# Reworked tail of the raw Bass DLRM kernel: smaller gather units in the last group, per-sample pair products for its second half, and a finer split of the PSUM evacuation between VectorE and ScalarE

A Trainium2 kernel in raw Bass, reviewed for correctness before it was run.

## The reference

~~~python
import numpy as np
import jax
import jax.numpy as jnp
def _softmax(x, axis=-1):
    return jax.nn.softmax(x, axis=axis)
def _gelu(x):
    return jax.nn.gelu(x, approximate=True)
def _silu(x):
    return jax.nn.silu(x)
def _sigmoid(x):
    return jax.nn.sigmoid(x)
def _layernorm(x, axis=-1, eps=1e-05):
    m = jnp.mean(x, axis=axis, keepdims=True)
    v = jnp.var(x, axis=axis, keepdims=True)
    return (x - m) / jnp.sqrt(v + eps)
def _scatter_add(tgt, idx, src, axis=0):
    return tgt.at[idx].add(src)
def _segment_sum(src, seg, n):
    return jax.ops.segment_sum(src, seg, n)
kernel_name = 'mk_rec_standalone_d1_rec_r8_c63112'
def setup_inputs(seed: int=0):
    np.random.seed(seed)
    _w = jnp.asarray
    def _rec_inputs():
        import jax
        import jax.numpy as jnp
        _rk = jax.random.key(seed)
        r_dense_x = 8.7408e-05 + 1.0001 * jax.random.normal(jax.random.fold_in(_rk, 1), (512, 13), jnp.float32)
        r_sparse_x = jnp.stack([jax.random.randint(jax.random.fold_in(jax.random.fold_in(_rk, 2), 0), (512,), 2, 12500, jnp.int32), jax.random.randint(jax.random.fold_in(jax.random.fold_in(_rk, 2), 1), (512,), 1, 99999, jnp.int32), jax.random.randint(jax.random.fold_in(jax.random.fold_in(_rk, 2), 2), (512,), 0, 12500, jnp.int32), jax.random.randint(jax.random.fold_in(jax.random.fold_in(_rk, 2), 3), (512,), 0, 12500, jnp.int32), jax.random.randint(jax.random.fold_in(jax.random.fold_in(_rk, 2), 4), (512,), 10, 99997, jnp.int32), jax.random.randint(jax.random.fold_in(jax.random.fold_in(_rk, 2), 5), (512,), 0, 99993, jnp.int32), jax.random.randint(jax.random.fold_in(jax.random.fold_in(_rk, 2), 6), (512,), 2, 99999, jnp.int32), jax.random.randint(jax.random.fold_in(jax.random.fold_in(_rk, 2), 7), (512,), 1, 99995, jnp.int32), jax.random.randint(jax.random.fold_in(jax.random.fold_in(_rk, 2), 8), (512,), 0, 12500, jnp.int32), jax.random.randint(jax.random.fold_in(jax.random.fold_in(_rk, 2), 9), (512,), 2, 99999, jnp.int32), jax.random.randint(jax.random.fold_in(jax.random.fold_in(_rk, 2), 10), (512,), 0, 99999, jnp.int32), jax.random.randint(jax.random.fold_in(jax.random.fold_in(_rk, 2), 11), (512,), 6, 99999, jnp.int32), jax.random.randint(jax.random.fold_in(jax.random.fold_in(_rk, 2), 12), (512,), 0, 99999, jnp.int32), jax.random.randint(jax.random.fold_in(jax.random.fold_in(_rk, 2), 13), (512,), 3, 99996, jnp.int32), jax.random.randint(jax.random.fold_in(jax.random.fold_in(_rk, 2), 14), (512,), 0, 99999, jnp.int32), jax.random.randint(jax.random.fold_in(jax.random.fold_in(_rk, 2), 15), (512,), 3, 99997, jnp.int32), jax.random.randint(jax.random.fold_in(jax.random.fold_in(_rk, 2), 16), (512,), 0, 99999, jnp.int32), jax.random.randint(jax.random.fold_in(jax.random.fold_in(_rk, 2), 17), (512,), 0, 99998, jnp.int32), jax.random.randint(jax.random.fold_in(jax.random.fold_in(_rk, 2), 18), (512,), 10, 99997, jnp.int32), jax.random.randint(jax.random.fold_in(jax.random.fold_in(_rk, 2), 19), (512,), 0, 99999, jnp.int32), jax.random.randint(jax.random.fold_in(jax.random.fold_in(_rk, 2), 20), (512,), 0, 12500, jnp.int32), jax.random.randint(jax.random.fold_in(jax.random.fold_in(_rk, 2), 21), (512,), 1, 12500, jnp.int32), jax.random.randint(jax.random.fold_in(jax.random.fold_in(_rk, 2), 22), (512,), 1, 99997, jnp.int32), jax.random.randint(jax.random.fold_in(jax.random.fold_in(_rk, 2), 23), (512,), 2, 12500, jnp.int32), jax.random.randint(jax.random.fold_in(jax.random.fold_in(_rk, 2), 24), (512,), 1, 12500, jnp.int32), jax.random.randint(jax.random.fold_in(jax.random.fold_in(_rk, 2), 25), (512,), 2, 99995, jnp.int32)], axis=1)
        return (r_dense_x, r_sparse_x)
    r_dense_x, r_sparse_x = _rec_inputs()
    def _L0_rec_setup():
        import jax, jax.numpy as jnp
        import numpy as np
        B = 4096
        NUM_SPARSE = 26
        VOCAB = 12500
        EMB = 128
        DENSE_IN = 13
        N_FIELDS = NUM_SPARSE + 1
        INTER_DIM = N_FIELDS * (N_FIELDS - 1) // 2
        TOP_IN = EMB + INTER_DIM
        key = jax.random.key(seed)
        ks = jax.random.split(key, 12)
        inp = {'dense_x': jax.random.normal(ks[0], (B, DENSE_IN), dtype=jnp.float32), 'sparse_x': jax.random.randint(ks[1], (B, NUM_SPARSE), 0, VOCAB, dtype=jnp.int64), 'emb_tables': jax.random.normal(ks[2], (NUM_SPARSE, VOCAB, EMB), dtype=jnp.float32) * 0.02, 'bw1': jax.random.normal(ks[3], (DENSE_IN, 256), dtype=jnp.float32) * 0.1, 'bb1': jnp.zeros((256,), dtype=jnp.float32), 'bw2': jax.random.normal(ks[4], (256, EMB), dtype=jnp.float32) * 0.05, 'bb2': jnp.zeros((EMB,), dtype=jnp.float32), 'tw1': jax.random.normal(ks[5], (TOP_IN, 128), dtype=jnp.float32) * 0.05, 'tb1': jnp.zeros((128,), dtype=jnp.float32), 'tw2': jax.random.normal(ks[6], (128, 64), dtype=jnp.float32) * 0.1, 'tb2': jnp.zeros((64,), dtype=jnp.float32), 'tw3': jax.random.normal(ks[7], (64, 1), dtype=jnp.float32) * 0.1, 'tb3': jnp.zeros((1,), dtype=jnp.float32)}
        return inp
    _L0_rec_all = _L0_rec_setup()
    _L0_rec_in = {k: v for k, v in _L0_rec_all.items() if k in ('emb_tables', 'bw1', 'bb1', 'bw2', 'bb2', 'tw1', 'tb1', 'tw2', 'tb2', 'tw3', 'tb3')}
    del _L0_rec_all
    return {'r_dense_x': r_dense_x, 'r_sparse_x': r_sparse_x, 'L0_rec_emb_tables': _L0_rec_in['emb_tables'], 'L0_rec_bw1': _L0_rec_in['bw1'], 'L0_rec_bb1': _L0_rec_in['bb1'], 'L0_rec_bw2': _L0_rec_in['bw2'], 'L0_rec_bb2': _L0_rec_in['bb2'], 'L0_rec_tw1': _L0_rec_in['tw1'], 'L0_rec_tb1': _L0_rec_in['tb1'], 'L0_rec_tw2': _L0_rec_in['tw2'], 'L0_rec_tb2': _L0_rec_in['tb2'], 'L0_rec_tw3': _L0_rec_in['tw3'], 'L0_rec_tb3': _L0_rec_in['tb3']}
def reference(r_dense_x, r_sparse_x, L0_rec_emb_tables, L0_rec_bw1, L0_rec_bb1, L0_rec_bw2, L0_rec_bb2, L0_rec_tw1, L0_rec_tb1, L0_rec_tw2, L0_rec_tb2, L0_rec_tw3, L0_rec_tb3):
    import jax
    import jax.numpy as jnp
    def _L0_rec_ref(dense_x, sparse_x, emb_tables, bw1, bb1, bw2, bb2, tw1, tb1, tw2, tb2, tw3, tb3):
        import jax, jax.numpy as jnp
        import numpy as np
        B = 4096
        NUM_SPARSE = 26
        VOCAB = 12500
        EMB = 128
        DENSE_IN = 13
        N_FIELDS = NUM_SPARSE + 1
        INTER_DIM = N_FIELDS * (N_FIELDS - 1) // 2
        TOP_IN = EMB + INTER_DIM
        h = jax.nn.relu(dense_x @ bw1 + bb1)
        x_bottom = jax.nn.relu(h @ bw2 + bb2)
        field_idx = jnp.arange(NUM_SPARSE)[None, :]
        sparse_embs = emb_tables[field_idx, sparse_x]
        combined = jnp.concatenate([x_bottom[:, None, :], sparse_embs], axis=1)
        interactions = jnp.einsum('bfd,bgd->bfg', combined, combined)
        rows, cols = np.triu_indices(N_FIELDS, k=1)
        x_int = interactions[:, rows, cols]
        x_final = jnp.concatenate([x_bottom, x_int], axis=-1)
        t = jax.nn.relu(x_final @ tw1 + tb1)
        t = jax.nn.relu(t @ tw2 + tb2)
        logits = t @ tw3 + tb3
        return jax.nn.sigmoid(logits)
    y = _L0_rec_ref(r_dense_x, r_sparse_x, L0_rec_emb_tables, L0_rec_bw1, L0_rec_bb1, L0_rec_bw2, L0_rec_bb2, L0_rec_tw1, L0_rec_tb1, L0_rec_tw2, L0_rec_tb2, L0_rec_tw3, L0_rec_tb3)
    return y
_drawn_inputs = setup_inputs
def setup_inputs(seed=0):
    import zlib
    import numpy as np
    out = dict(_drawn_inputs(seed))
    spreads = {'L0_rec_bb1': (0.0, 0.8),
     'L0_rec_bb2': (0.0, 0.8),
     'L0_rec_tb1': (0.0, 1.935),
     'L0_rec_tb2': (0.0, 2.0)}
    factors = {'r_dense_x': 5.77,
     'L0_rec_emb_tables': 8.0,
     'L0_rec_bw1': 4.993,
     'L0_rec_bw2': 4.877,
     'L0_rec_tw1': 4.279,
     'L0_rec_tw2': 3.216}
    for name, (base, spread) in spreads.items():
        noise = np.random.default_rng([zlib.crc32(name.encode()), seed]).standard_normal(out[name].shape)
        drawn = base * np.exp(spread * noise) if base else spread * noise
        out[name] = jnp.asarray(drawn.astype(out[name].dtype))
    for name, factor in factors.items():
        out[name] = (out[name] * factor).astype(out[name].dtype)
    return out
~~~

## The kernel before

This version passed the check below.

~~~python
import concourse.bass as bass
from concourse import mybir
from contextlib import ExitStack
from math import lcm
P = 128
BATCH = 512
SPARSE = 26
VOCAB = 12500
EMB = 128
DENSE = 13
HID = 256
T1, T2 = 128, 64
HH = HID // P
SLOT = 32
QUAD = P // SLOT
GROUP_ROWS = lcm(SPARSE, P)
GROUP_CHUNKS = GROUP_ROWS // P
GROUP = GROUP_ROWS // SPARSE
GROUPS = BATCH // GROUP
ROUNDS = GROUPS // 2
BANK = 512
UNITS = [(0, 4), (4, 7), (7, 10), (10, 13)]
LAST_UNITS = UNITS[:3] + [(10, 12), (12, 13)]
SPLIT = 4
PART = -(-SPARSE // SPLIT)
PAIR_ROWS = SLOT * SPLIT
BATCH_QUADS = 8
BANK_QUADS = 4
BATCHES = GROUP // QUAD // BATCH_QUADS
LEAD = 4
def units_of(group):
    return LAST_UNITS if group == GROUPS - 1 else UNITS
def quads_after(c1):
    return c1 * P // SPARSE // QUAD
TURN = 2 * GROUP
HEADS = [(0, TURN), (TURN, 2 * TURN), (2 * TURN, 3 * TURN), (3 * TURN, 3 * TURN + GROUP),
         (3 * TURN + GROUP, BATCH)]
def evacuation_pieces(c0, c1):
    row, end, out = c0 * P, c1 * P, []
    while row < end:
        b, f = divmod(row, SPARSE)
        if f or end - row < SPARSE:
            n = min(SPARSE - f, end - row)
            out.append((row - c0 * P, 1, b, f, n))
            row += n
        else:
            k = (end - row) // SPARSE
            out.append((row - c0 * P, k, b, 0, SPARSE))
            row += k * SPARSE
    return out
IDENT = 0
BW2 = IDENT + P
TW1X = BW2 + HH * EMB
TW2 = TW1X + T1
TW3 = TW2 + T2
BB1 = TW3 + 1
BB2 = BB1 + HH
TB1 = BB2 + 1
TB2 = TB1 + 1
TB3 = TB2 + 1
WEIGHTS = TB3 + 1
def dlrm(nc, index_base, dense_bw1, weights, pair_weights, table, out):
    fp32, i32, u32 = mybir.dt.float32, mybir.dt.int32, mybir.dt.uint32
    ALU = mybir.AluOpType
    ACT = mybir.ActivationFunctionType
    LAST = GROUPS - 1
    NU = len(UNITS)
    ctx = ExitStack()
    with ctx:
        def sb(name, shape, dt=fp32):
            return ctx.enter_context(nc.sbuf_tensor(name, shape, dt))
        def sem(name):
            return ctx.enter_context(nc.semaphore(name))
        def ps(name, banks):
            return ctx.enter_context(nc.psum_tensor(name, [P, banks * BANK], fp32))
        rows_T = [ps(f"rows_T{i}", 1) for i in range(2)]
        products = [ps(f"products{h}", BATCH_QUADS // BANK_QUADS) for h in range(BATCHES)]
        top1_ps, top2_ps = ps("top1_ps", 1), ps("top2_ps", 1)
        raw = sb("raw", [P, GROUPS * GROUP_CHUNKS + GROUP_CHUNKS], i32)
        wrap = sb("wrap", [P, GROUPS, GROUP_CHUNKS], i32)
        wrapped = sb("wrapped", [P, GROUPS, GROUP_CHUNKS], i32)
        row_index = sb("row_index", [P, GROUPS, GROUP_CHUNKS], u32)
        db = sb("db", [DENSE, BATCH + HID])
        w = sb("w", [P, WEIGHTS])
        wp = sb("wp", [PAIR_ROWS, PART, T1])
        hidden = sb("hidden", [P, HH, BATCH])
        rows = sb("rows", [P, GROUPS * GROUP_CHUNKS, EMB])
        fields = sb("fields", [EMB, BATCH, SLOT])
        pairs = sb("pairs", [PAIR_ROWS, PART, TURN])
        top1 = sb("top1", [T1, TURN])
        top2 = sb("top2", [T2, TURN])
        probs = sb("probs", [1, BATCH])
        warm = sb("warm", [1, 1])
        index_loaded, dense_loaded, weights_loaded, pair_weights_loaded, stored = map(
            sem, ["index_loaded", "dense_loaded", "weights_loaded", "pair_weights_loaded", "stored"])
        gathered = [sem(f"gathered{c}") for c in range(GROUPS * GROUP_CHUNKS)]
        wrap_done, wrapped_done = sem("wrap_done"), sem("wrapped_done")
        index_ready = sem("index_ready")
        hidden_made, hidden_ready = sem("hidden_made"), sem("hidden_ready")
        bottom_made, bottom_ready = sem("bottom_made"), sem("bottom_ready")
        cleared = sem("cleared")
        transposed = sem("transposed")
        fields_ready = sem("fields_ready")
        multiplied = sem("multiplied")
        taken_dve = [sem(f"taken_dve{h}") for h in range(BATCHES)]
        taken_act = [sem(f"taken_act{h}") for h in range(BATCHES)]
        top1_made, top1_ready = sem("top1_made"), sem("top1_ready")
        top2_made, top2_ready = sem("top2_made"), sem("top2_ready")
        logits_made, probs_ready = sem("logits_made"), sem("probs_ready")
        warmed = sem("warmed")
        def unit_number(group, u):
            return NU * group + u
        def take_pairs(copy, group, h, quadrants, b0=0, b1=BATCH_QUADS // BANK_QUADS):
            src = products[h][:, :].rearrange("p (b c) -> p b c", c=BANK)[
                :, :, 0:BANK_QUADS * QUAD * SPARSE].rearrange(
                "p b (q s g) -> p s g b q", s=QUAD, g=SPARSE)
            a = group % 2
            dst = pairs[:, :, a * GROUP:(a + 1) * GROUP].rearrange(
                "p g (h b q s) -> p h s g b q", h=BATCHES, q=BANK_QUADS, s=QUAD)
            for s in quadrants:
                for j in range(SPLIT):
                    g0, g1 = j * PART, min((j + 1) * PART, SPARSE)
                    last = copy(dst[SLOT * j:SLOT * (j + 1), h, s, 0:g1 - g0, b0:b1],
                                src[SLOT * s:SLOT * (s + 1), s, g0:g1, b0:b1])
            return last
        block = ctx.enter_context(nc.Block())
        @block.sync
        def _(sp):
            sp.dma_start(raw[:, :], index_base).then_inc(index_loaded, 16)
            sp.dma_start(w[:, :], weights).then_inc(weights_loaded, 16)
            sp.dma_start(wp[:, :, :], pair_weights).then_inc(pair_weights_loaded, 16)
            sp.wait_ge(probs_ready, len(HEADS))
            sp.dma_start(out, probs[:, :]).then_inc(stored, 16)
            sp.wait_ge(stored, 16)
        @block.gpsimd
        def _(pool):
            for c in range(GROUPS * GROUP_CHUNKS):
                group, k = divmod(c, GROUP_CHUNKS)
                if c < 2:
                    pool.wait_ge(index_ready, c + 1)
                if c >= 2 * LEAD:
                    pool.wait_ge(transposed, c - LEAD + 1)
                nc.gpsimd.indirect_dma_start(
                    rows[:, c, :], None, table,
                    bass.IndirectOffsetOnAxis(row_index[:, group, k:k + 1], 0)
                ).then_inc(gathered[c], 16)
        @block.vector
        def _(dve):
            def make_indices(i0, i1, made):
                c0, c1 = i0 * GROUP_CHUNKS, i1 * GROUP_CHUNKS
                given = raw[:, c0:c1].rearrange("p (i c) -> p i c", c=GROUP_CHUNKS)
                base = raw[:, GROUPS * GROUP_CHUNKS:].unsqueeze(1).to_broadcast([P, i1 - i0, GROUP_CHUNKS])
                nc.vector.tensor_scalar(wrap[:, i0:i1, :], given, 0.0, float(VOCAB),
                                        ALU.is_lt, ALU.mult).then_inc(wrap_done, 1)
                dve.wait_ge(wrap_done, made)
                nc.vector.scalar_tensor_tensor(wrapped[:, i0:i1, :], given, float(VOCAB - 1),
                                               wrap[:, i0:i1, :], ALU.min, ALU.add).then_inc(wrapped_done, 1)
                dve.wait_ge(wrapped_done, made)
                nc.vector.scalar_tensor_tensor(row_index[:, i0:i1, :], wrapped[:, i0:i1, :], 0.0, base,
                                               ALU.max, ALU.add).then_inc(index_ready, 1)
            dve.wait_ge(index_loaded, 16)
            make_indices(0, 1, 1)
            make_indices(1, GROUPS, 2)
            nc.vector.memset(fields[:, :, SPARSE + 1:SLOT], 0.0)
            nc.vector.memset(pairs[SLOT * (SPLIT - 1):, SPARSE - PART * (SPLIT - 1):, :],
                             0.0).then_inc(cleared, 1)
            def fields_in(group, u):
                c0, c1 = units_of(group)[u]
                v = unit_number(group, u)
                dve.wait_ge(transposed, group * GROUP_CHUNKS + c1)
                for col, n, b, f, nf in evacuation_pieces(c0, c1):
                    b += group * GROUP
                    ins = nc.vector.tensor_copy(
                        fields[:, b:b + n, 1 + f:1 + f + nf],
                        rows_T[v % 2][:, col:col + n * nf].rearrange("p (n f) -> p n f", f=nf))
                ins.then_inc(fields_ready, 1)
            def pairs_in(group, h):
                dve.wait_ge(multiplied, BATCHES * group + h + 1)
                take_pairs(nc.vector.tensor_copy, group, h, (0, 1)).then_inc(taken_dve[h], 1)
            fields_in(0, 0)
            for group in range(LAST):
                fields_in(group, 1)
                fields_in(group, 2)
                pairs_in(group, 0)
                fields_in(group, 3)
                fields_in(group + 1, 0)
                pairs_in(group, 1)
            def last_pairs_in(n, h, quadrants, b0, b1):
                dve.wait_ge(multiplied, BATCHES * LAST + n)
                take_pairs(nc.vector.tensor_copy, LAST, h, quadrants, b0, b1).then_inc(taken_dve[h], 1)
            fields_in(LAST, 1)
            fields_in(LAST, 2)
            last_pairs_in(1, 0, (0, 1), 0, 2)
            fields_in(LAST, 3)
            last_pairs_in(2, 1, (0,), 0, 1)
            fields_in(LAST, 4)
            last_pairs_in(3, 1, (0, 1), 1, 2)
        @block.scalar
        def _(act):
            act.dma_start(db[:, :], dense_bw1).then_inc(dense_loaded, 16)
            nc.scalar.activation(warm[:, :], nc.const_aps.tensor(0.0, (1, 1), fp32),
                                 ACT.Sigmoid).then_inc(warmed, 1)
            act.wait_ge(weights_loaded, 16)
            for h in range(HH):
                act.wait_ge(hidden_made, h + 1)
                nc.scalar.activation(hidden[:, h, :], rows_T[h][:, 0:BATCH], ACT.Relu,
                                     bias=w[:, BB1 + h:BB1 + h + 1]).then_inc(hidden_ready, 1)
            act.wait_ge(bottom_made, 1)
            nc.scalar.activation(fields[:, :, 0], products[0][:, 0:BATCH], ACT.Relu,
                                 bias=w[:, BB2:BB2 + 1]).then_inc(bottom_ready, 1)
            def pairs_in(group, h):
                act.wait_ge(multiplied, BATCHES * group + h + 1)
                take_pairs(nc.scalar.copy, group, h, (2, 3)).then_inc(taken_act[h], 1)
            def relu1(i):
                n = HEADS[i][1] - HEADS[i][0]
                act.wait_ge(top1_made, i + 1)
                nc.scalar.activation(top1[:, 0:n], top1_ps[:, 0:n], ACT.Relu,
                                     bias=w[:, TB1:TB1 + 1]).then_inc(top1_ready, 1)
            def relu2(i):
                n = HEADS[i][1] - HEADS[i][0]
                act.wait_ge(top2_made, i + 1)
                nc.scalar.activation(top2[:, 0:n], top2_ps[0:T2, 0:n], ACT.Relu,
                                     bias=w[0:T2, TB2:TB2 + 1]).then_inc(top2_ready, 1)
            def sigmoid(i):
                lo, hi = HEADS[i]
                act.wait_ge(logits_made, i + 1)
                nc.scalar.activation(probs[:, lo:hi], top2_ps[0:1, TURN:TURN + hi - lo],
                                     ACT.Sigmoid, bias=w[0:1, TB3:TB3 + 1]).then_inc(probs_ready, 1)
            for t in range(ROUNDS):
                if t > 0:
                    relu1(t - 1)
                    relu2(t - 1)
                pairs_in(2 * t, 0)
                if t > 0:
                    sigmoid(t - 1)
                pairs_in(2 * t, 1)
                if t < ROUNDS - 1:
                    pairs_in(2 * t + 1, 0)
                    pairs_in(2 * t + 1, 1)
            def last_pairs_in(n, h, quadrants, b0, b1):
                act.wait_ge(multiplied, BATCHES * LAST + n)
                take_pairs(nc.scalar.copy, LAST, h, quadrants, b0, b1).then_inc(taken_act[h], 1)
            relu1(3)
            last_pairs_in(1, 0, (2, 3), 0, 2)
            relu2(3)
            sigmoid(3)
            last_pairs_in(2, 1, (1, 2, 3), 0, 1)
            last_pairs_in(3, 1, (2, 3), 1, 2)
            relu1(4)
            relu2(4)
            sigmoid(4)
        @block.tensor
        def _(pe):
            pe.wait_ge(dense_loaded, 16)
            for h in range(HH):
                nc.tensor.matmul(rows_T[h][:, 0:BATCH], db[:, BATCH + h * P:BATCH + (h + 1) * P],
                                 db[:, 0:BATCH], start=True, stop=True).then_inc(hidden_made, 1)
            pe.wait_ge(weights_loaded, 16)
            for h in range(HH):
                pe.wait_ge(hidden_ready, h + 1)
                ins = nc.tensor.matmul(products[0][:, 0:BATCH], w[:, BW2 + h * EMB:BW2 + (h + 1) * EMB],
                                       hidden[:, h, :], start=(h == 0), stop=(h == HH - 1))
            ins.then_inc(bottom_made, 1)
            def keep_busy(spare, n):
                for _ in range(n):
                    nc.tensor.matmul(spare, w[:, IDENT:IDENT + P], w[:, IDENT:IDENT + P],
                                     start=True, stop=True)
            def transposes(group, u):
                c0, c1 = units_of(group)[u]
                v = unit_number(group, u)
                if v >= 2:
                    pe.wait_ge(fields_ready, v - 1)
                for k in range(c0, c1):
                    c = group * GROUP_CHUNKS + k
                    block_T = rows_T[v % 2][:, (k - c0) * P:(k - c0 + 1) * P]
                    keep_busy(block_T, 1)
                    pe.wait_ge(gathered[c], 16)
                    nc.tensor.transpose(block_T, rows[:, c, :], w[:, IDENT:IDENT + P]).then_inc(transposed, 1)
            def multiply(group, u):
                pe.wait_ge(fields_ready, unit_number(group, u) + 1)
                units = units_of(group)
                q0 = quads_after(units[u - 1][1]) if u else 0
                for q in range(q0, quads_after(units[u][1])):
                    h, at = divmod(q, BATCH_QUADS)
                    if at == 0 and group > 0:
                        pe.wait_ge(taken_dve[h], group)
                        pe.wait_ge(taken_act[h], group)
                    n = QUAD * SPARSE
                    col = at // BANK_QUADS * BANK + at % BANK_QUADS * n
                    four = fields[:, group * GROUP + q * QUAD:group * GROUP + (q + 1) * QUAD, :]
                    ins = nc.tensor.matmul(products[h][:, col:col + n], four, four[:, :, 1:1 + SPARSE],
                                           start=True, stop=True)
                    if at == BATCH_QUADS - 1 or (group, h, at) == (LAST, 1, BANK_QUADS - 1):
                        ins.then_inc(multiplied, 1)
            def layer1(i):
                lo, hi = HEADS[i]
                at = lo % TURN
                if i > 0:
                    pe.wait_ge(top1_ready, i)
                nc.tensor.matmul(top1_ps[:, 0:hi - lo], w[:, TW1X:TW1X + T1],
                                 fields[:, lo:hi, 0], start=True, stop=False)
                for h in range(BATCHES):
                    takes = hi // GROUP + (hi == BATCH and h == 1)
                    pe.wait_ge(taken_dve[h], takes)
                    pe.wait_ge(taken_act[h], takes)
                for g in range(PART):
                    ins = nc.tensor.matmul(top1_ps[:, 0:hi - lo], wp[:, g, :], pairs[:, g, at:at + hi - lo],
                                           start=False, stop=(g == PART - 1))
                ins.then_inc(top1_made, 1)
            def layer2(i):
                n = HEADS[i][1] - HEADS[i][0]
                pe.wait_ge(top1_ready, i + 1)
                if i > 0:
                    pe.wait_ge(probs_ready, i)
                nc.tensor.matmul(top2_ps[0:T2, 0:n], w[:, TW2:TW2 + T2], top1[:, 0:n],
                                 start=True, stop=True).then_inc(top2_made, 1)
            def layer3(i):
                n = HEADS[i][1] - HEADS[i][0]
                pe.wait_ge(top2_ready, i + 1)
                nc.tensor.matmul(top2_ps[0:1, TURN:TURN + n], w[0:T2, TW3:TW3 + 1], top2[:, 0:n],
                                 start=True, stop=True).then_inc(logits_made, 1)
            transposes(0, 0)
            pe.wait_ge(cleared, 1)
            pe.wait_ge(bottom_ready, 1)
            pe.wait_ge(pair_weights_loaded, 16)
            for group in range(LAST):
                head = group // 2 - 1
                trailing = group % 2 == 0 and group > 0
                transposes(group, 1)
                multiply(group, 0)
                if trailing:
                    layer1(head)
                transposes(group, 2)
                if trailing:
                    layer2(head)
                multiply(group, 1)
                transposes(group, 3)
                if trailing:
                    layer3(head)
                multiply(group, 2)
                transposes(group + 1, 0)
                multiply(group, 3)
            multiply(LAST, 0)
            transposes(LAST, 1)
            layer1(3)
            multiply(LAST, 1)
            layer2(3)
            transposes(LAST, 2)
            multiply(LAST, 2)
            layer3(3)
            transposes(LAST, 3)
            transposes(LAST, 4)
            multiply(LAST, 3)
            multiply(LAST, 4)
            keep_busy(rows_T[0][:, 0:P], 4)
            layer1(4)
            layer2(4)
            layer3(4)
def pair_weight_order():
    import numpy as np
    where = -np.ones((SPLIT, SLOT, PART), np.int64)
    rows, cols = np.triu_indices(SPARSE + 1, k=1)
    for n, (f, g) in enumerate(zip(rows, cols)):
        where[(g - 1) // PART, f, (g - 1) % PART] = EMB + n
    return where.reshape(PAIR_ROWS, PART)
def kernel(r_dense_x, r_sparse_x, L0_rec_emb_tables, L0_rec_bw1, L0_rec_bb1, L0_rec_bw2, L0_rec_bb2,
           L0_rec_tw1, L0_rec_tb1, L0_rec_tw2, L0_rec_tb2, L0_rec_tw3, L0_rec_tb3):
    import numpy as np
    import concourse.bacc as bacc
    from concourse.bass_utils import run_bass_kernel_spmd
    chunks = GROUPS * GROUP_CHUNKS
    index = np.asarray(r_sparse_x).reshape(chunks, P).T
    base = ((np.arange(GROUP_ROWS) % SPARSE) * VOCAB).astype(np.int32).reshape(GROUP_CHUNKS, P).T
    def columns(a, rows=P):
        a = np.asarray(a)
        out = np.zeros((P, a.shape[1]), a.dtype)
        out[:a.shape[0]] = a
        return out
    bw2 = np.asarray(L0_rec_bw2)
    tw1 = np.asarray(L0_rec_tw1)
    weights = np.concatenate([
        np.eye(P, dtype=np.float32), *[bw2[h * P:(h + 1) * P] for h in range(HH)], tw1[:EMB],
        np.asarray(L0_rec_tw2), columns(L0_rec_tw3), np.asarray(L0_rec_bb1).reshape(HH, P).T,
        np.asarray(L0_rec_bb2)[:, None], np.asarray(L0_rec_tb1)[:, None],
        columns(np.asarray(L0_rec_tb2)[:, None]), columns(np.asarray(L0_rec_tb3)[:, None])], axis=1)
    where = pair_weight_order()
    pair_weights = np.zeros((PAIR_ROWS, PART, T1), tw1.dtype)
    pair_weights[where >= 0] = tw1[where[where >= 0]]
    arrays = {
        "index_base": np.ascontiguousarray(np.concatenate([index, base], axis=1)),
        "dense_bw1": np.ascontiguousarray(np.concatenate([np.asarray(r_dense_x).T, np.asarray(L0_rec_bw1)], axis=1)),
        "weights": np.ascontiguousarray(weights),
        "pair_weights": pair_weights,
        "table": np.asarray(L0_rec_emb_tables).reshape(SPARSE * VOCAB, EMB),
    }
    assert weights.shape[1] == WEIGHTS
    nc = bacc.Bacc("TRN2", target_bir_lowering=False, num_devices=1)
    args = [nc.dram_tensor(n, a.shape, mybir.dt.from_np(a.dtype), kind="ExternalInput").ap()
            for n, a in arrays.items()]
    out = nc.dram_tensor("out", (1, BATCH), mybir.dt.float32, kind="ExternalOutput").ap()
    dlrm(nc, *args, out)
    got = run_bass_kernel_spmd(nc, [arrays], core_ids=[0])
    return got.results[0]["out"].reshape(BATCH, 1)
~~~

## The change

The change shortens the end of the kernel, where the last gathered chunks gate the final head. The last group's tail is cut into units of two, two, one and one chunks. The second half of that group is multiplied one sample at a time, so each sample's pair products start once its rows are transposed, without waiting for a full quad. The products go to quadrant 0 of four separate banks, and the copies into `pairs` are shared between VectorE and ScalarE by (sample slot, part) places. PE work is interleaved so that transposes, single products and the trailing head fill each other's gaps.

~~~diff
--- before.py
+++ after.py
@@ -19,9 +19,9 @@
 GROUPS = BATCH // GROUP
 ROUNDS = GROUPS // 2
 BANK = 512
 UNITS = [(0, 4), (4, 7), (7, 10), (10, 13)]
-LAST_UNITS = UNITS[:3] + [(10, 12), (12, 13)]
+LAST_UNITS = UNITS[:2] + [(7, 9), (9, 11), (11, 12), (12, 13)]
 SPLIT = 4
 PART = -(-SPARSE // SPLIT)
 PAIR_ROWS = SLOT * SPLIT
 BATCH_QUADS = 8
@@ -34,8 +34,11 @@
     return c1 * P // SPARSE // QUAD
 TURN = 2 * GROUP
 HEADS = [(0, TURN), (TURN, 2 * TURN), (2 * TURN, 3 * TURN), (3 * TURN, 3 * TURN + GROUP),
          (3 * TURN + GROUP, BATCH)]
+def samples_after(c1):
+    return c1 * P // SPARSE
+PLACES = [(s, j) for s in range(QUAD) for j in range(SPLIT)]
 def evacuation_pieces(c0, c1):
     row, end, out = c0 * P, c1 * P, []
     while row < end:
         b, f = divmod(row, SPARSE)
@@ -109,20 +112,33 @@
         logits_made, probs_ready = sem("logits_made"), sem("probs_ready")
         warmed = sem("warmed")
         def unit_number(group, u):
             return NU * group + u
-        def take_pairs(copy, group, h, quadrants, b0=0, b1=BATCH_QUADS // BANK_QUADS):
+        def take_pairs(copy, group, h, places):
             src = products[h][:, :].rearrange("p (b c) -> p b c", c=BANK)[
                 :, :, 0:BANK_QUADS * QUAD * SPARSE].rearrange(
                 "p b (q s g) -> p s g b q", s=QUAD, g=SPARSE)
             a = group % 2
             dst = pairs[:, :, a * GROUP:(a + 1) * GROUP].rearrange(
                 "p g (h b q s) -> p h s g b q", h=BATCHES, q=BANK_QUADS, s=QUAD)
-            for s in quadrants:
-                for j in range(SPLIT):
-                    g0, g1 = j * PART, min((j + 1) * PART, SPARSE)
-                    last = copy(dst[SLOT * j:SLOT * (j + 1), h, s, 0:g1 - g0, b0:b1],
-                                src[SLOT * s:SLOT * (s + 1), s, g0:g1, b0:b1])
+            for s, j in places:
+                g0, g1 = j * PART, min((j + 1) * PART, SPARSE)
+                last = copy(dst[SLOT * j:SLOT * (j + 1), h, s, 0:g1 - g0],
+                            src[SLOT * s:SLOT * (s + 1), s, g0:g1])
+            return last
+        def singles(u):
+            b0 = max(samples_after(LAST_UNITS[u][0]), BATCH_QUADS * QUAD)
+            b1 = samples_after(LAST_UNITS[u][1])
+            bank = {2: products[1][:, 0:BANK], 3: products[1][:, BANK:2 * BANK],
+                    4: products[0][:, 0:BANK], 5: products[0][:, BANK:2 * BANK]}[u]
+            return b0, b1, bank[0:SLOT, 0:(b1 - b0) * SPARSE]
+        def take_singles(copy, u, parts):
+            b0, b1, src = singles(u)
+            src = src.rearrange("p (b g) -> p g b", g=SPARSE)
+            for j in parts:
+                g0, g1 = j * PART, min((j + 1) * PART, SPARSE)
+                last = copy(pairs[SLOT * j:SLOT * (j + 1), 0:g1 - g0, GROUP + b0:GROUP + b1],
+                            src[:, g0:g1, :])
             return last
         block = ctx.enter_context(nc.Block())
         @block.sync
         def _(sp):
@@ -175,27 +191,30 @@
                         rows_T[v % 2][:, col:col + n * nf].rearrange("p (n f) -> p n f", f=nf))
                 ins.then_inc(fields_ready, 1)
             def pairs_in(group, h):
                 dve.wait_ge(multiplied, BATCHES * group + h + 1)
-                take_pairs(nc.vector.tensor_copy, group, h, (0, 1)).then_inc(taken_dve[h], 1)
+                take_pairs(nc.vector.tensor_copy, group, h, PLACES[:8]).then_inc(taken_dve[h], 1)
             fields_in(0, 0)
             for group in range(LAST):
                 fields_in(group, 1)
                 fields_in(group, 2)
                 pairs_in(group, 0)
                 fields_in(group, 3)
                 fields_in(group + 1, 0)
                 pairs_in(group, 1)
-            def last_pairs_in(n, h, quadrants, b0, b1):
-                dve.wait_ge(multiplied, BATCHES * LAST + n)
-                take_pairs(nc.vector.tensor_copy, LAST, h, quadrants, b0, b1).then_inc(taken_dve[h], 1)
+            def singles_in(u, parts):
+                dve.wait_ge(multiplied, BATCHES * LAST + u)
+                take_singles(nc.vector.tensor_copy, u, parts).then_inc(taken_dve[1], 1)
             fields_in(LAST, 1)
             fields_in(LAST, 2)
-            last_pairs_in(1, 0, (0, 1), 0, 2)
+            dve.wait_ge(multiplied, BATCHES * LAST + 1)
+            take_pairs(nc.vector.tensor_copy, LAST, 0, PLACES[:6]).then_inc(taken_dve[0], 1)
             fields_in(LAST, 3)
-            last_pairs_in(2, 1, (0,), 0, 1)
+            singles_in(2, (0, 1))
             fields_in(LAST, 4)
-            last_pairs_in(3, 1, (0, 1), 1, 2)
+            singles_in(3, (0, 1))
+            fields_in(LAST, 5)
+            singles_in(5, (0, 1))
         @block.scalar
         def _(act):
             act.dma_start(db[:, :], dense_bw1).then_inc(dense_loaded, 16)
             nc.scalar.activation(warm[:, :], nc.const_aps.tensor(0.0, (1, 1), fp32),
@@ -209,9 +228,9 @@
             nc.scalar.activation(fields[:, :, 0], products[0][:, 0:BATCH], ACT.Relu,
                                  bias=w[:, BB2:BB2 + 1]).then_inc(bottom_ready, 1)
             def pairs_in(group, h):
                 act.wait_ge(multiplied, BATCHES * group + h + 1)
-                take_pairs(nc.scalar.copy, group, h, (2, 3)).then_inc(taken_act[h], 1)
+                take_pairs(nc.scalar.copy, group, h, PLACES[8:]).then_inc(taken_act[h], 1)
             def relu1(i):
                 n = HEADS[i][1] - HEADS[i][0]
                 act.wait_ge(top1_made, i + 1)
                 nc.scalar.activation(top1[:, 0:n], top1_ps[:, 0:n], ACT.Relu,
@@ -236,17 +255,20 @@
                 pairs_in(2 * t, 1)
                 if t < ROUNDS - 1:
                     pairs_in(2 * t + 1, 0)
                     pairs_in(2 * t + 1, 1)
-            def last_pairs_in(n, h, quadrants, b0, b1):
-                act.wait_ge(multiplied, BATCHES * LAST + n)
-                take_pairs(nc.scalar.copy, LAST, h, quadrants, b0, b1).then_inc(taken_act[h], 1)
+            def singles_in(u, parts):
+                act.wait_ge(multiplied, BATCHES * LAST + u)
+                take_singles(nc.scalar.copy, u, parts).then_inc(taken_act[1], 1)
             relu1(3)
-            last_pairs_in(1, 0, (2, 3), 0, 2)
+            act.wait_ge(multiplied, BATCHES * LAST + 1)
+            take_pairs(nc.scalar.copy, LAST, 0, PLACES[6:]).then_inc(taken_act[0], 1)
             relu2(3)
+            singles_in(2, (2, 3))
             sigmoid(3)
-            last_pairs_in(2, 1, (1, 2, 3), 0, 1)
-            last_pairs_in(3, 1, (2, 3), 1, 2)
+            singles_in(3, (2, 3))
+            singles_in(4, (0, 1, 2, 3))
+            singles_in(5, (2, 3))
             relu1(4)
             relu2(4)
             sigmoid(4)
         @block.tensor
@@ -264,14 +286,14 @@
             def keep_busy(spare, n):
                 for _ in range(n):
                     nc.tensor.matmul(spare, w[:, IDENT:IDENT + P], w[:, IDENT:IDENT + P],
                                      start=True, stop=True)
-            def transposes(group, u):
+            def transposes(group, u, first=0, blocks=GROUP_CHUNKS):
                 c0, c1 = units_of(group)[u]
                 v = unit_number(group, u)
-                if v >= 2:
+                if v >= 2 and first == 0:
                     pe.wait_ge(fields_ready, v - 1)
-                for k in range(c0, c1):
+                for k in range(c0 + first, min(c0 + first + blocks, c1)):
                     c = group * GROUP_CHUNKS + k
                     block_T = rows_T[v % 2][:, (k - c0) * P:(k - c0 + 1) * P]
                     keep_busy(block_T, 1)
                     pe.wait_ge(gathered[c], 16)
@@ -289,21 +311,31 @@
                     col = at // BANK_QUADS * BANK + at % BANK_QUADS * n
                     four = fields[:, group * GROUP + q * QUAD:group * GROUP + (q + 1) * QUAD, :]
                     ins = nc.tensor.matmul(products[h][:, col:col + n], four, four[:, :, 1:1 + SPARSE],
                                            start=True, stop=True)
-                    if at == BATCH_QUADS - 1 or (group, h, at) == (LAST, 1, BANK_QUADS - 1):
+                    if at == BATCH_QUADS - 1:
                         ins.then_inc(multiplied, 1)
+            def multiply_singles(u, first=0, last=GROUP):
+                if first == 0:
+                    pe.wait_ge(fields_ready, unit_number(LAST, u) + 1)
+                b0, b1, bank = singles(u)
+                for i in range(first, min(last, b1 - b0)):
+                    one = fields[:, LAST * GROUP + b0 + i, :]
+                    ins = nc.tensor.matmul(bank[:, i * SPARSE:(i + 1) * SPARSE], one, one[:, 1:1 + SPARSE],
+                                           start=True, stop=True)
+                if last >= b1 - b0:
+                    ins.then_inc(multiplied, 1)
             def layer1(i):
                 lo, hi = HEADS[i]
                 at = lo % TURN
                 if i > 0:
                     pe.wait_ge(top1_ready, i)
                 nc.tensor.matmul(top1_ps[:, 0:hi - lo], w[:, TW1X:TW1X + T1],
                                  fields[:, lo:hi, 0], start=True, stop=False)
                 for h in range(BATCHES):
-                    takes = hi // GROUP + (hi == BATCH and h == 1)
-                    pe.wait_ge(taken_dve[h], takes)
-                    pe.wait_ge(taken_act[h], takes)
+                    more = hi == BATCH and h == 1
+                    pe.wait_ge(taken_dve[h], hi // GROUP + 2 * more)
+                    pe.wait_ge(taken_act[h], hi // GROUP + 3 * more)
                 for g in range(PART):
                     ins = nc.tensor.matmul(top1_ps[:, 0:hi - lo], wp[:, g, :], pairs[:, g, at:at + hi - lo],
                                            start=False, stop=(g == PART - 1))
                 ins.then_inc(top1_made, 1)
@@ -342,18 +374,29 @@
                 multiply(group, 3)
             multiply(LAST, 0)
             transposes(LAST, 1)
             layer1(3)
+            transposes(LAST, 2, 0, 1)
             multiply(LAST, 1)
+            transposes(LAST, 2, 1, 1)
             layer2(3)
-            transposes(LAST, 2)
-            multiply(LAST, 2)
+            pe.wait_ge(taken_dve[1], LAST)
+            pe.wait_ge(taken_act[1], LAST)
+            multiply_singles(2, 0, 6)
+            transposes(LAST, 3, 0, 1)
+            multiply_singles(2, 6)
+            transposes(LAST, 3, 1, 1)
+            multiply_singles(3, 0, 5)
+            transposes(LAST, 4)
+            multiply_singles(3, 5)
             layer3(3)
-            transposes(LAST, 3)
-            transposes(LAST, 4)
-            multiply(LAST, 3)
-            multiply(LAST, 4)
-            keep_busy(rows_T[0][:, 0:P], 4)
+            pe.wait_ge(taken_dve[0], GROUPS)
+            pe.wait_ge(taken_act[0], GROUPS)
+            multiply_singles(4)
+            transposes(LAST, 5)
+            keep_busy(rows_T[0][:, 0:P], 2)
+            multiply_singles(5)
+            keep_busy(rows_T[0][:, 0:P], 2)
             layer1(4)
             layer2(4)
             layer3(4)
 def pair_weight_order():
~~~

## The check

The check is the build for the chip, then a run in the instruction-level simulator with its race detector on. The run must end, and the outputs must be finite and agree with the reference within bounds. The ways it can end:

A. it passes
B. a data race: two accesses to the same memory (SBUF, PSUM or DRAM) that nothing orders, a PSUM bank conflict among them
C. a semaphore race: a wait that different increments can meet, or an increment or clear that is not ordered with a wait and can change what the wait sees
D. deadlock or hang: instructions wait on each other for ever, whether the build finds the cycle, the simulator stops, or the run times out
E. NaN or inf turns up in an output or on the way
F. wrong values: finite, but they differ from the reference by more than the check allows
G. a read of memory that was never written or still holds another tile's data, or an access out of bounds
H. the build refuses the kernel: no space, an operand or instruction that the hardware rules do not allow, or a check of the builder such as low-precision accumulation
I. the chip stops the program with an error

## The review, before the run

**Coverage of the last group (least trust).** `quads_after(7)` is 896 // 26 // 4 = 34 // 4 = 8. So `multiply(LAST, 0)` and `multiply(LAST, 1)` cover quads 0 to 7, which are samples 0 to 31.

The singles must then start at 32. They start at `b0 = max(samples_after(LAST_UNITS[u][0]), BATCH_QUADS * QUAD)`. For u=2 this is max(34, 32) = 34. The four ranges are 34–44, 44–54, 54–59 and 59–64.

Samples 32 and 33 of the last group are in neither path. They are complete after unit 1, but they do not fill a quad. The old `multiply(LAST, 2)` took them in quad 8. The split `multiply_singles(2, 0, 6)` then `multiply_singles(2, 6)` looks meant for 12 samples; only 10 exist.

`take_singles` writes columns `GROUP + b0:GROUP + b1`, so `pairs` columns 96 and 97 are not rewritten. They still hold group 5's samples 32 and 33, because `a = group % 2` is 1 for both groups. `layer1(4)` reads columns 64 to 127. Outputs 480 and 481 therefore mix their own bottom vector with the pair products of samples 352 and 353. The data is finite and was written, so neither NaN nor an uninitialised read arises.

**Will it show?** With the scaled inputs the bottom vector has spread near 29 before its ReLU. The bottom/embedding dots are near 37. These pairs supply roughly 40 of about 63 in the first top layer's spread. Logits are of order 90, so the sigmoid is mostly saturated, and a wrong logit shows mainly when its sign changes. Two wrong samples may both escape, so a lucky pass is possible.

**PSUM sharing.** `PLACES[:6]` and `PLACES[6:]` make VectorE and ScalarE both read quadrant 1 of `products[0]`. `singles_in(2)`, `(3)` and `(5)` make both read quadrant 0 of one bank. The old code kept the engines in separate quadrants. The Trainium skill's "PSUM — Partial Sum Buffer" counts read against read on one bank and quadrant as a collision on silicon. No write is involved, so an ordinary race check would not object. This is the second risk.

**PE writes against readers.**
- u=2 and u=3 use the two banks of `products[1]`, behind `pe.wait_ge(taken_dve[1], LAST)` and the ScalarE twin.
- u=4 and u=5 reuse `products[0]`, behind both `taken[0] >= GROUPS`, after both engines have finished `take_pairs(LAST, 0)`. Safe.
- `keep_busy(rows_T[0][:, 0:P], 2)` follows `multiply_singles(4)`, which waited for `fields_ready >= 33`, so unit 32 is evacuated. Safe.

**Counts.**
- `multiplied`: 14, then 15 for the first half, then 16 to 19 for the singles. The waits `BATCHES * LAST + u` match.
- `taken_dve[1]`: 7 + 3 = 10 against 8 + 2.
- `taken_act[1]`: 7 + 4 = 11 against 8 + 3.
- `taken[0]`: 8 on each engine.
- `fields_ready` reaches 34, as `multiply_singles(5)` needs.

**Split transposes.** Chunks are still visited 7, 8, 9, 10, 11, 12, so `transposed` keeps its meaning for VectorE and the gathers. The later half-calls skip the slot wait, which the first half already made.

**Deadlock.** `layer3(3)` needs `relu2(3)`, which ScalarE runs before `singles_in(2)`. `sigmoid(3)` needs only `layer3(3)`, and PE asks only for the earlier ScalarE take. VectorE's `fields_in(LAST, 3..5)` depends on products that PE has already issued. No cycle found.

**Operand shapes.** The single product is [32, 26] at partition 0; at most 260 columns fit one bank. Copies are [32, 7 or 5, n] on both sides. Partition starts are multiples of 32, as before.

**RAW on `fields`.** Each single range ends at its unit's last complete sample, and boundary samples 44, 54 and 59 wait for the next unit. Safe.

A 0.24, B 0.16, C 0.01, D 0.02, E 0.01, F 0.52, G 0.02, H 0.01, I 0.01

Forecast: F

## The result

The version failed with a data race.

~~~text
PsumBankConflict: PSUM bank conflict (core 0): DVE READ(products0) and the earlier Activation READ(products0) both use PSUM bank 2, partitions 32-63, and nothing orders them: the earlier instruction is Activation instruction #129 and engine DVE is only synchronized with Activation instructions through #126. Two engines may not access one 2048-byte PSUM bank within the same 32-partition quadrant at the same time, reads included and whether or not their bytes overlap (here partitions 32-63 on Activation and 32-63 on DVE): the bank is one single-ported RAM per partition and the hardware does not arbitrate. On trn2 the NEFF runs to completion and NRT reports TRAINIUM_NC_ERROR_TYPE_PSUM_COLLISION (NRT_EXEC_COMPLETED_WITH_ERR, code 1004), a colliding read can return corrupted data and a colliding Activation or DVE write is mostly dropped; measured for every pairing of a PE write, an Activation read or write and a DVE read or write in one block, clean across quadrants and across banks. Order the two with a semaphore wait, or put them on different banks. (neuron-cc's scheduler fences such pairs, in a pass concourse does not run; Tile serializes the accesses to each PSUM bank.)
Prior Instruction I-906 : ACT TensorCopy out=[dt.float32@pairs_set+86081:[[896, 32], [128, 5], [4, 8]]] in=[dt.float32@products0_set+32815:[[1024, 32], [1, 5], [512, 2], [104, 4]]] 
Current Instruction I-725 : DVE TensorCopy out=[dt.float32@pairs_set+65:[[896, 32], [128, 7], [4, 8]]] in=[dt.float32@products0_set+32794:[[1024, 32], [1, 7], [512, 2], [104, 4]]] 
~~~

## The repair

A later version passed the same check. Against the failing version:

~~~diff
--- before.py
+++ after.py
@@ -125,19 +125,25 @@
                 last = copy(dst[SLOT * j:SLOT * (j + 1), h, s, 0:g1 - g0],
                             src[SLOT * s:SLOT * (s + 1), s, g0:g1])
             return last
-        def singles(u):
+        def late_samples(u):
             b0 = max(samples_after(LAST_UNITS[u][0]), BATCH_QUADS * QUAD)
             b1 = samples_after(LAST_UNITS[u][1])
             bank = {2: products[1][:, 0:BANK], 3: products[1][:, BANK:2 * BANK],
                     4: products[0][:, 0:BANK], 5: products[0][:, BANK:2 * BANK]}[u]
-            return b0, b1, bank[0:SLOT, 0:(b1 - b0) * SPARSE]
-        def take_singles(copy, u, parts):
-            b0, b1, src = singles(u)
-            src = src.rearrange("p (b g) -> p g b", g=SPARSE)
-            for j in parts:
+            return b0, b1, bank
+        def take_late(copy, u, odd=None):
+            b0, b1, bank = late_samples(u)
+            if odd is None:
+                src = bank[0:SLOT, 0:(b1 - b0) * SPARSE].rearrange("p (b g) -> p g b", g=SPARSE)
+                dst = pairs[:, :, GROUP + b0:GROUP + b1]
+            else:
+                n = (b1 - b0 + 1 - odd) // 2
+                src = bank[SLOT * odd:SLOT * (odd + 1), 0:n * 2 * SPARSE].rearrange(
+                    "p (d s g) -> p s g d", s=2, g=SPARSE)[:, odd]
+                dst = pairs[:, :, GROUP + b0 + odd:GROUP + b1:2]
+            for j in range(SPLIT):
                 g0, g1 = j * PART, min((j + 1) * PART, SPARSE)
-                last = copy(pairs[SLOT * j:SLOT * (j + 1), 0:g1 - g0, GROUP + b0:GROUP + b1],
-                            src[:, g0:g1, :])
+                last = copy(dst[SLOT * j:SLOT * (j + 1), 0:g1 - g0, :], src[:, g0:g1, :])
             return last
         block = ctx.enter_context(nc.Block())
         @block.sync
@@ -201,19 +207,17 @@
                 fields_in(group, 3)
                 fields_in(group + 1, 0)
                 pairs_in(group, 1)
-            def singles_in(u, parts):
-                dve.wait_ge(multiplied, BATCHES * LAST + u)
-                take_singles(nc.vector.tensor_copy, u, parts).then_inc(taken_dve[1], 1)
             fields_in(LAST, 1)
             fields_in(LAST, 2)
             dve.wait_ge(multiplied, BATCHES * LAST + 1)
-            take_pairs(nc.vector.tensor_copy, LAST, 0, PLACES[:6]).then_inc(taken_dve[0], 1)
+            take_pairs(nc.vector.tensor_copy, LAST, 0, PLACES[:8]).then_inc(taken_dve[0], 1)
             fields_in(LAST, 3)
-            singles_in(2, (0, 1))
             fields_in(LAST, 4)
-            singles_in(3, (0, 1))
             fields_in(LAST, 5)
-            singles_in(5, (0, 1))
+            dve.wait_ge(multiplied, BATCHES * LAST + 4)
+            take_late(nc.vector.tensor_copy, 4).then_inc(taken_dve[1], 1)
+            dve.wait_ge(multiplied, BATCHES * LAST + 5)
+            take_late(nc.vector.tensor_copy, 5, 0).then_inc(taken_dve[1], 1)
         @block.scalar
         def _(act):
             act.dma_start(db[:, :], dense_bw1).then_inc(dense_loaded, 16)
@@ -256,18 +260,17 @@
                 if t < ROUNDS - 1:
                     pairs_in(2 * t + 1, 0)
                     pairs_in(2 * t + 1, 1)
-            def singles_in(u, parts):
-                act.wait_ge(multiplied, BATCHES * LAST + u)
-                take_singles(nc.scalar.copy, u, parts).then_inc(taken_act[1], 1)
             relu1(3)
             act.wait_ge(multiplied, BATCHES * LAST + 1)
-            take_pairs(nc.scalar.copy, LAST, 0, PLACES[6:]).then_inc(taken_act[0], 1)
+            take_pairs(nc.scalar.copy, LAST, 0, PLACES[8:]).then_inc(taken_act[0], 1)
             relu2(3)
-            singles_in(2, (2, 3))
+            act.wait_ge(multiplied, BATCHES * LAST + 2)
+            take_late(nc.scalar.copy, 2).then_inc(taken_act[1], 1)
             sigmoid(3)
-            singles_in(3, (2, 3))
-            singles_in(4, (0, 1, 2, 3))
-            singles_in(5, (2, 3))
+            act.wait_ge(multiplied, BATCHES * LAST + 3)
+            take_late(nc.scalar.copy, 3).then_inc(taken_act[1], 1)
+            act.wait_ge(multiplied, BATCHES * LAST + 5)
+            take_late(nc.scalar.copy, 5, 1).then_inc(taken_act[1], 1)
             relu1(4)
             relu2(4)
             sigmoid(4)
@@ -314,14 +317,15 @@
                                            start=True, stop=True)
                     if at == BATCH_QUADS - 1:
                         ins.then_inc(multiplied, 1)
-            def multiply_singles(u, first=0, last=GROUP):
+            def multiply_late(u, step, first=0, last=GROUP):
                 if first == 0:
                     pe.wait_ge(fields_ready, unit_number(LAST, u) + 1)
-                b0, b1, bank = singles(u)
-                for i in range(first, min(last, b1 - b0)):
-                    one = fields[:, LAST * GROUP + b0 + i, :]
-                    ins = nc.tensor.matmul(bank[:, i * SPARSE:(i + 1) * SPARSE], one, one[:, 1:1 + SPARSE],
-                                           start=True, stop=True)
+                b0, b1, bank = late_samples(u)
+                for i in range(first, min(last, b1 - b0), step):
+                    n = min(step, b1 - b0 - i)
+                    some = fields[:, LAST * GROUP + b0 + i:LAST * GROUP + b0 + i + n, :]
+                    ins = nc.tensor.matmul(bank[0:n * SLOT, i * SPARSE:(i + n) * SPARSE], some,
+                                           some[:, :, 1:1 + SPARSE], start=True, stop=True)
                 if last >= b1 - b0:
                     ins.then_inc(multiplied, 1)
             def layer1(i):
@@ -333,8 +337,8 @@
                                  fields[:, lo:hi, 0], start=True, stop=False)
                 for h in range(BATCHES):
                     more = hi == BATCH and h == 1
-                    pe.wait_ge(taken_dve[h], hi // GROUP + 2 * more)
-                    pe.wait_ge(taken_act[h], hi // GROUP + 3 * more)
+                    pe.wait_ge(taken_dve[h], hi // GROUP + 1 * more)
+                    pe.wait_ge(taken_act[h], hi // GROUP + 2 * more)
                 for g in range(PART):
                     ins = nc.tensor.matmul(top1_ps[:, 0:hi - lo], wp[:, g, :], pairs[:, g, at:at + hi - lo],
                                            start=False, stop=(g == PART - 1))
@@ -381,20 +385,20 @@
             layer2(3)
             pe.wait_ge(taken_dve[1], LAST)
             pe.wait_ge(taken_act[1], LAST)
-            multiply_singles(2, 0, 6)
+            multiply_late(2, 1, 0, 6)
             transposes(LAST, 3, 0, 1)
-            multiply_singles(2, 6)
+            multiply_late(2, 1, 6)
             transposes(LAST, 3, 1, 1)
-            multiply_singles(3, 0, 5)
+            multiply_late(3, 1, 0, 5)
             transposes(LAST, 4)
-            multiply_singles(3, 5)
+            multiply_late(3, 1, 5)
             layer3(3)
             pe.wait_ge(taken_dve[0], GROUPS)
             pe.wait_ge(taken_act[0], GROUPS)
-            multiply_singles(4)
+            multiply_late(4, 1)
             transposes(LAST, 5)
             keep_busy(rows_T[0][:, 0:P], 2)
-            multiply_singles(5)
+            multiply_late(5, 2)
             keep_busy(rows_T[0][:, 0:P], 2)
             layer1(4)
             layer2(4)
~~~

## Which parts matter

Each of these was run through the same check:

- only the part of the repair at lines 336 to 337 (from `pe.wait_ge(taken_dve[h], hi // GROUP + 2 * more)`) of the failing version: failed with a data race, as before
- the repair without its part at lines 336 to 337 (from `pe.wait_ge(taken_dve[h], hi // GROUP + 2 * more)`) of the failing version: deadlocked ("DeadlockException: Deadlock detected! / simulate(): machine quiescent with 8 timeline(s) still parked — deadlock: /   core 0 I-1589: parked on SemWait { wait: SyncWait { sync_type: semaphore, id: 221, ant_name: Some("taken_dve1"), wait_mode: sem_ge_imm, wait_value: Some(10), wait_reg: None }, receive_overhead_ns: 12 }")

## Why

**The fault.** The change cuts the evacuation of the last group's first half at a place that is not a quadrant boundary. `PLACES` lists `(s, j)` with `s` outermost, four parts for each `s`. VectorE takes `PLACES[:6]`, which ends with (1,0) and (1,1). ScalarE takes `PLACES[6:]`, which begins with (1,2) and (1,3). `take_pairs` reads `src[SLOT * s:SLOT * (s + 1), s, g0:g1]`, so all four places with s=1 read partitions 32-63. Both engines therefore read one quadrant of the two banks of `products[0]`.

**The two accesses.** The message prints a row of 1024 elements for `products0`.
- The ScalarE read starts at 32815 = 32 × 1024 + 26 + 21. That is s=1, g=21, five fields: place (1,3), the second of `PLACES[6:]`.
- The VectorE read starts at 32794 = 32 × 1024 + 26. That is s=1, g=0, seven fields: place (1,0), the fifth of `PLACES[:6]`.

Outside the last group ScalarE takes only `PLACES[8:]`, so a ScalarE read of (1,3) belongs to the last group.

**No order.** Directly before these copies both engines wait for `multiplied` to reach `BATCHES * LAST + 1` = 15. That orders each behind the PE, not behind the other's copies. `taken_dve[0]` and `taken_act[0]` are waited on by the PE alone. The columns differ, but the checker's unit is bank × quadrant, reads included.

**More of the same.** `singles_in(2, ...)`, `singles_in(3, ...)` and `singles_in(5, ...)` also appear on both engines. `singles` returns `bank[0:SLOT, ...]`, so each pair reads quadrant 0 of one bank after the same wait. The message names one conflict, in the first half, and does not report these. Restoring only the `PLACES` cut would probably move the report to them (not run).

**What the repair does.**
- `PLACES[:8]` and `PLACES[8:]` put VectorE back on quadrants 0-1 and ScalarE on 2-3. This removes the reported pair.
- Units 2 and 3 go to ScalarE whole and unit 4 to VectorE whole.
- Unit 5 stays shared, but `multiply_late(5, 2)` multiplies two samples at a time. Counted from the unit's first sample, even samples land in partitions 0-31 for VectorE, odd samples in 32-63 for ScalarE.

This is a cure: among these copies no two engines share a bank and quadrant without order, and the tool's own text calls separate quadrants clean.

**The wait totals.** Lines 336-337 do not remove the race; alone they failed as before. They are needed because the repair makes fewer increments. VectorE now posts 7 + 2 = 9 on `taken_dve[1]`, and ScalarE 7 + 3 = 10 on `taken_act[1]`. Without those lines `layer1(4)` waits for `taken_dve[1]` to reach 8 + 2 = 10. The run without them deadlocked on that semaphore and value. The move from `singles` to `late` names is not a cure by itself.

**Not settled.** By the printed lines, samples 32 and 33 of the last group are in no product path: `multiply(LAST, 1)` ends at 31 and unit 2 starts at max(34, 32) = 34. The repair keeps that `b0` line and passed, so this gap does not fail the check. The pass does not show outputs 480 and 481 to be right, and the runs do not show how far off they are. The other parts of the repair were not run apart.

## On a chip

It can do harm on a chip. The Trainium skill's "PSUM — Partial Sum Buffer" reports that ScalarE and VectorE reads overlapping on one bank and quadrant raise `PSUM_COLLISION` (status 1004), even at disjoint columns, and that colliding readers mostly get wrong data; the tool message names the same error and says a colliding read can return corrupted data. Whether these particular copies would overlap in time on silicon is not shown.

## The review in hindsight

The review found the faulty lines and the right rule, then chose another letter. It wrote that `PLACES[:6]` and `PLACES[6:]` "make VectorE and ScalarE both read quadrant 1 of `products[0]`", and that read against read on one bank and quadrant is a collision.

The step that went wrong is "No write is involved, so an ordinary race check would not object." That assumed the checker's model is narrower than the chip rule just cited. The list of outcomes argued the other way: B counts a PSUM bank conflict among the data races. So did the code. Every split in the kernel before the change keeps the engines on separate quadrants of a bank, even the uneven tail one: `(0,)` against `(1, 2, 3)`. The ordinary groups still cut at `PLACES[:8]`. With four parts for each `s`, a cut at six leaves that pattern, and no semaphore passes between the two engines' copies.

The first risk, samples 32 and 33, is sound arithmetic on the printed lines. The later version keeps the same `b0` line and passed, so as a forecast of a value failure it did not hold. The review's own estimate that the sigmoid is "mostly saturated" and that a lucky pass is possible was reason to rank it below an unordered same-quadrant access. No run contradicts the increment counts. The deadlock analysis was not tested, because the run of this version failed on the race.

## What to carry to other kernels

When PSUM evacuation is divided between VectorE and ScalarE, list the bank and the 32-partition quadrant that each engine's copies read, and require every shared pair to be ordered by a semaphore. Disjoint columns and read-only access are no defence. After rebalancing copies between engines, recount the increments on each semaphore against every wait total, since a total that is too high deadlocks and one that is too low lets the wait pass early.
